# A change to a kernel

A Trainium2 kernel in raw Bass. Each change is traced through the code before it is run; then its result is given, and at the end why.

## The inputs

From the reference program:

~~~python
kernel_name = 'mk_prb_d1_jaxref_r4_0c5936'
_drawn_inputs = setup_inputs
def setup_inputs(seed: int=0):
    np.random.seed(seed)
    _w = jnp.asarray
    def _L0_attn_setup():
        import jax, jax.numpy as jnp
        import numpy as np
        HIDDEN = 512
        KEY = 512
        EPS = 1e-05
        key = jax.random.key(seed)
        k1, k2, k3 = jax.random.split(key, 3)
        B, S = (4, 512)
        x = jax.random.normal(k1, (B, S, HIDDEN), dtype=jnp.float32)
        bq = 1.0 / np.sqrt(HIDDEN)
        qkv = jax.random.uniform(k2, (HIDDEN, KEY * 3), minval=-bq, maxval=bq, dtype=jnp.float32)
        bo = 1.0 / np.sqrt(KEY)
        o_proj = jax.random.uniform(k3, (KEY, HIDDEN), minval=-bo, maxval=bo, dtype=jnp.float32)
        gamma = jnp.ones((HIDDEN,), dtype=jnp.float32)
        beta = jnp.zeros((HIDDEN,), dtype=jnp.float32)
        return {'x': x, 'qkv': qkv, 'o_proj': o_proj, 'gamma': gamma, 'beta': beta}
    _L0_attn_in = _L0_attn_setup()
    def _L0_ffn_setup():
        import jax, jax.numpy as jnp
        import numpy as np
        def _sparsify_2to4(h):
            B, S, I = h.shape
            g = h.reshape(B, S, I // 4, 4)
            a = jnp.abs(g)
            _, idx = jax.lax.top_k(a, 2)
            pos = jnp.arange(4)
            mask = (pos == idx[..., 0:1]) | (pos == idx[..., 1:2])
            return (g * mask.astype(g.dtype)).reshape(B, S, I)
        key = jax.random.key(seed)
        k1, k2, k3, k4 = jax.random.split(key, 4)
        B, S, H, I = (4, 512, 512, 2048)
        x = jax.random.normal(k1, (B, S, H), dtype=jnp.float32)
        w_gate = jax.random.normal(k2, (H, I), dtype=jnp.float32) / np.sqrt(H)
        w_up = jax.random.normal(k3, (H, I), dtype=jnp.float32) / np.sqrt(H)
        w_down = jax.random.normal(k4, (I, H), dtype=jnp.float32) / np.sqrt(I)
        return {'x': x, 'w_gate': w_gate, 'w_up': w_up, 'w_down': w_down}
    _L0_ffn_in = _L0_ffn_setup()
    _d = {'L0_attn_x': _L0_attn_in['x'], 'L0_attn_qkv': _L0_attn_in['qkv'], 'L0_attn_o_proj': _L0_attn_in['o_proj'], 'L0_attn_gamma': _L0_attn_in['gamma'], 'L0_attn_beta': _L0_attn_in['beta'], 'L0_ffn_w_gate': _L0_ffn_in['w_gate'], 'L0_ffn_w_up': _L0_ffn_in['w_up'], 'L0_ffn_w_down': _L0_ffn_in['w_down']}
    _x0 = _d['L0_attn_x']
    _d['L0_attn_x'] = jax.random.normal(jax.random.fold_in(jax.random.key(seed), 1), (1, 2048, 512), dtype=_x0.dtype)
    del _x0
    return _d
def setup_inputs(seed=0):
    import zlib
    import numpy as np
    out = dict(_drawn_inputs(seed))
    spreads = {'L0_attn_gamma': (1.0, 0.6), 'L0_attn_beta': (0.0, 0.526)}
    factors = {'L0_attn_qkv': 3.124, 'L0_attn_o_proj': 2.993}
    for name, (base, spread) in spreads.items():
        noise = np.random.default_rng([zlib.crc32(name.encode()), seed]).standard_normal(out[name].shape)
        drawn = base * np.exp(spread * noise) if base else spread * noise
        out[name] = jnp.asarray(drawn.astype(out[name].dtype))
    for name, factor in factors.items():
        out[name] = (out[name] * factor).astype(out[name].dtype)
    return out
~~~

## The kernel

This version passes the check below. Parts that the changes do not touch are left out, as marked.

~~~python
import concourse.bass as bass
from concourse import mybir
from contextlib import ExitStack
ALU = mybir.AluOpType
ACT = mybir.ActivationFunctionType
AX = mybir.AxisListType
F32 = mybir.dt.float32
F32R = mybir.dt.float32r
BF16 = mybir.dt.bfloat16
P = 128
W = 512
EPS = 1e-5
MASKED = -3.0e38
A11, A12, A22, S3, S1, S2, S4 = range(7)
B11, B21, B22, T1, T2, T3, T4 = range(7)
NOP = 7
def attention_ffn(nc, x, x_t, qkv_t, o_proj, gamma, beta, w_units, w_down, out):
    _, S, D = x.shape
    KT = D // P
    NT = S // P
    NCH = S // W
    TC = W // P
    G = 4
    NJ = w_down.shape[0] // (G * P)
    SCALE = float(D) ** -0.5
# ... lines 26 to 33 left out
    row_stats_dram = nc.dram_tensor("row_stats", (NCH, 4, TC, P), F32, kind="Internal").ap()
    xn_dram = nc.dram_tensor("xn_t", (NCH, KT, P, W), F32, kind="Internal").ap()
    resid_dram = nc.dram_tensor("resid", (NT, P, D), F32, kind="Internal").ap()
    NQ = 2 * NJ
    NWU = NQ * 4
    NDU = NJ * 2
    NU = NWU + NDU
    wop_dram = nc.dram_tensor("w_operands", (NWU, P, 2 * NOP * P), F32, kind="Internal").ap()
    dwop_dram = nc.dram_tensor("down_operands", (NJ, 2, P, 2 * 2 * D), F32, kind="Internal").ap()
    def fills(kind, n):
        return [(kind, n, k) for k in range(KT)]
    qk, vo = fills("qk_weight", 0), fills("vo_weight", 0)
    xh, z, v = ([fills(kind, c) for c in range(NCH)] for kind in ("xh", "z", "v"))
    x_stats, x_rstd, x_scale, xh_pre, row_turn, xw_load, row_store, row_spread, xt_load, xn_store = (
        [(kind, c, 0) for c in range(NCH)] for kind in ("x_stats", "x_rstd", "x_scale", "xh_pre", "row_turn", "xw_load", "row_store",
                                                        "row_spread", "xt_load", "xn_store"))
# ... lines 50 to 60 left out
    before = {7: [z[2][0], *z[2][1:4]]}
# ... lines 62 to 90 left out
    def key_tiles(i):
        return [range(g, min(g + TC, i + 1)) for g in range(0, i + 1, TC)]
    RUNS = ((0, 24), (24, NU))
    def passes(step):
        kind, n, _ = step
        if kind in ("qk_weight", "vo_weight", "z", "v"):
            return 12
        if kind in ("scores", "attend"):
            return 3 * (n + 1)
        return 0
    def paced(a, b, run):
        first, last = run
        total, count = sum(passes(step) for step in steps[a:b]), last + 2 - first
        placed, gone, done = [], 0, 0
        for step in steps[a:b]:
            placed.append(step)
            gone += passes(step)
            while done < count and done * total < gone * count:
                placed.append(("unit", first + done, run is RUNS[1]))
                done += 1
        return placed
# ... lines 112 to 114 left out
    HEAD = 2
    turn_no, prod_no, split_no, group_no = {}, {}, {}, {}
    def groups_of(kind, i):
        ng = len(key_tiles(i))
        return range(0, min(HEAD, ng)) if kind == "head" else range(HEAD, ng)
# ... lines 120 to 122 left out
        elif kind in ("head", "attend"):
# ... lines 124 to 129 left out
        elif kind in ("qk_weight", "vo_weight", "z", "v"):
            prod_no[kind, n, k] = len(prod_no)
            split_no[kind, n, k] = len(split_no)
    PROD_RING, TURN_RING, PT_RING, STAGES = 4, 3, 2, 4
    with ExitStack() as ctx:
        def sem(name):
            return ctx.enter_context(nc.semaphore(name))
        KB = 1024
        base = (nc.sbuf_base + 31) // 32 * 32
        def at(name, offset, shape, dt):
            return nc.alloc_sbuf_tensor_at(name, shape, dt, offset=base + offset)
        bank = [ctx.enter_context(nc.psum_tensor(f"bank{b}", [P, W], F32)) for b in range(8)]
# ... lines 142 to 161 left out
        def stages(name, inside, shape, dt):
            return [[at(f"{name}{run}{s}", (o + inside) * KB, shape, dt) for s, o in enumerate(places)]
                    for run, places in enumerate(((24, 56, 88, 120), (128, 136, 144, 152)))]
# ... lines 165 to 172 left out
        acc = at("acc", 96 * KB, [P, 2 * TC, D], F32)
# ... lines 174 to 184 left out
        def small(name, cols, dt=F32):
            o = small_end[0]
            n = 1
            for c in cols:
                n *= c
            small_end[0] += (4 * n + 31) // 32 * 32
            return at(name, o, [P, *cols], dt)
# ... lines 192 to 204 left out
        affine_loaded = sem("affine_loaded")
        xw_loaded, xt_loaded = sem("xw_loaded"), [sem(f"xt_loaded{c}") for c in range(NCH)]
        row_stat_stored, spread_loaded = sem("row_stat_stored"), sem("spread_loaded")
        xn_stored = [sem(f"xn_stored{c}") for c in range(NCH)]
        w_loaded = [[sem(f"{m}_loaded{k}") for k in range(KT)] for m in ("wq", "wk", "wv", "wo")]
        w_hi_ready = [sem(f"{m}_hi_ready") for m in ("wq", "wk", "wv", "wo")]
        w_ready = [sem(f"{m}_ready") for m in ("wq", "wk", "wv", "wo")]
        wv_early_ready = sem("wv_early_ready")
        resid_stored = sem("resid_stored")
        rows_loaded = [sem("rows_loaded0"), sem("rows_loaded1")]
        consts_ready, pool_step = sem("consts_ready"), sem("pool_step")
        stats_ready, rstd_ready, rstd2_ready, scale_ready = sem("stats_ready"), sem("rstd_ready"), sem("rstd2_ready"), sem("scale_ready")
        rows_wide_ready, rows_turned, rows_copied = sem("rows_wide_ready"), sem("rows_turned"), sem("rows_copied")
        xn_ready, xh_scaled, xh_affine, xh_hi_ready, xh_ready = (sem(n) for n in ("xn_ready", "xh_scaled", "xh_affine", "xh_hi_ready", "xh_ready"))
        turn_full, turn_hi, turn_free = sem("turn_full"), sem("turn_hi"), sem("turn_free")
        prod_full, prod_hi, prod_free = sem("prod_full"), sem("prod_hi"), sem("prod_free")
        vec_step = sem("vec_step")
        max_ready, exp_ready, group_attended, rows_ready = sem("max_ready"), sem("exp_ready"), sem("group_attended"), sem("rows_ready")
        unit_loaded, unit_stored = [sem(f"unit_loaded{s}") for s in range(STAGES)], [sem(f"unit_stored{s}") for s in range(STAGES)]
        unit_step, unit_summed, unit_hi, unit_lo = sem("unit_step"), sem("unit_summed"), sem("unit_hi"), sem("unit_lo")
        X_loaded = [sem(f"X_loaded{o}") for o in (0, 1, 2)] + [sem("X_loaded_b12")]
        X_summed, X_hi_ready, X_ready = sem("X_summed"), sem("X_hi_ready"), sem("X_ready")
        wset_loaded = [sem("wset0_loaded"), sem("wset1_loaded")]
        dw_loaded, acc_loaded, out_stored = sem("dw_loaded"), sem("acc_loaded"), sem("out_stored")
        full = [sem("gate_full"), sem("up_full")]
        kept = [sem("gate_kept"), sem("up_kept")]
        summed = [sem("gate_summed"), sem("up_summed")]
        silu_ready, hid_ready, mag_ready = sem("silu_ready"), sem("hid_ready"), sem("mag_ready")
        pick_step, picked, hs_hi_ready, hs_ready = sem("pick_step"), sem("picked"), sem("hs_hi_ready"), sem("hs_ready")
        down_full, added = sem("down_full"), sem("added")
        PICK = 11
        X_ORDER = (B11, B21, T2, T3, T1, B22, T4)
        F_P1, F_P2, F_P6, F_P7, F_P5, F_P3, F_P4, FILLS = 1, 2, 3, 4, 5, 6, 7, 7
        N_Q = 2 * NQ
        ND = N_Q
        block = ctx.enter_context(nc.Block())
        def w_raw(m, k):
            return (raw if m < 2 else first_raw)[:, m % 2, k * W:(k + 1) * W]
        def pool_splits(m, k):
            return m == 2 and k in (0, KT - 1)
        def split_done(m, k):
            if pool_splits(m, k):
                return wv_early_ready, 1 if k == 0 else 2
            return w_ready[m], k if m == 2 else k + 1
        def is_down(u):
            return u >= NWU
        def run_of(u):
            return RUNS[1] if u >= RUNS[1][0] else RUNS[0]
        def in_run(u, run):
            return RUNS[run][0] <= u < RUNS[run][1]
        def stage_of(buffers, u):
            return buffers[0 if u < RUNS[0][1] else 1][u % STAGES]
        last_turn = {i: turn_no["probs", i, len(key_tiles(i)) - 1] + 1 for i in range(NT)}
        def a_tile(n, r):
            return hid_a[(2 * n + r) % 6]
        def b_tile(n, r):
            return hid_b[(2 * n + r) % 8]
        def unit_of(d, r):
            n = 2 * (d // 2) + r // 2
            return a_tile(n, r % 2) if d % 2 == 0 else b_tile(n, r % 2)
        down_half = [*range(ND - 2), ND - 1, ND - 2]
        def mag_at(i):
            return mag if i < ND - 2 else last_mag[i - (ND - 2)]
        def hs_hi_at(i):
            return hs_hi if i < ND - 2 else last_hi[i - (ND - 2)]
        def hs_lo_at(i):
            return hs_lo if i < ND - 2 else last_lo[i - (ND - 2)]
        def a_free(n):
            return G * (2 * ((n - 3) // 2) + 1) if n >= 3 else 0
        def b_free(n):
            return G * (2 * ((n - 4) // 2) + 2) if n >= 4 else 0
        @block.sync
        def _(sp):
            for k in range(KT):
                for m in (0, 1):
                    sp.dma_start(w_raw(m, k), qkv_tiles[m, k]).then_inc(w_loaded[m][k], 16)
            sp.dma_start(xw[:], x_chunks[0]).then_inc(xw_loaded, 16)
            sp.dma_start(gamma_t[:], gamma).then_inc(affine_loaded, 16)
            sp.dma_start(beta_t[:], beta).then_inc(affine_loaded, 16)
            for k in range(KT):
# ... lines 285 to 294 left out
            def load_unit(u):
                s = u % STAGES
                if u == 0:
                    sp.wait_ge(prod_full, prod_no["qk_weight", 0, KT - 1] + 1)
                    sp.wait_ge(rows_turned, 4)
                if u == RUNS[1][0]:
                    sp.wait_ge(prod_full, prod_no["z", NCH - 1, KT - 1] + 1)
# ... lines 302 to 308 left out
            def store_unit(u):
                s = u % STAGES
                sp.wait_ge(unit_lo, u + 1)
                if is_down(u):
                    dst = dwop_dram[(u - NWU) // 2, (u - NWU) % 2].rearrange("p (h x) -> p h x", h=2)
                    sp.dma_start(dst[:, 0, :], stage_of(d_hi, u)[:].bitcast(F32).rearrange("p r d -> p (r d)")).then_inc(unit_stored[s], 16)
                    sp.dma_start(dst[:, 1, :], stage_of(d_lo, u)[:].bitcast(F32).rearrange("p r d -> p (r d)")).then_inc(unit_stored[s], 16)
                else:
                    dst = wop_dram[u].rearrange("p (h x) -> p h x", h=2)
                    sp.dma_start(dst[:, 0, :], stage_of(u_hi, u)[:].bitcast(F32).rearrange("p o i -> p (o i)")).then_inc(unit_stored[s], 16)
                    sp.dma_start(dst[:, 1, :], stage_of(u_lo, u)[:].bitcast(F32).rearrange("p o i -> p (o i)")).then_inc(unit_stored[s], 16)
            def load_X(p, o, k0, c):
                sp.dma_start(X_raw[o][:], xn_dram[c, k0:k0 + 2].rearrange("k p w -> p k w")).then_inc(X_loaded[3 if o == T3 else o], 16)
            def load_set(n):
                q = n % NQ
                for m in range(4):
                    sp.dma_start(wset[n % 2][:, m, :, :, :].bitcast(F32).rearrange("p h o i -> p (h o i)"),
                                 wop_dram[4 * q + m]).then_inc(wset_loaded[n % 2], 16)
            def load_down(j):
                for h in range(2):
                    sp.dma_start(dw[:, h, :, :, :].bitcast(F32).rearrange("p s r d -> p (s r d)"), dwop_dram[j % NJ, h]).then_inc(dw_loaded, 16)
# ... lines 330 to 375 left out
        def _(pool):
            nc.gpsimd.memset(ident[:], 0.0).then_inc(pool_step, 1)
            nc.gpsimd.memset(causal[:], 0.0).then_inc(pool_step, 1)
            nc.gpsimd.memset(neg_half[:], -0.5).then_inc(pool_step, 1)
            pool.wait_ge(pool_step, 3)
            nc.gpsimd.affine_select(out=ident[:], in_=ident[:], compare_op=ALU.not_equal, fill=1.0, base=0,
                                    pattern=[[-1, P]], channel_multiplier=1).then_inc(consts_ready, 1)
            nc.gpsimd.affine_select(out=causal[:], in_=causal[:], compare_op=ALU.is_ge, fill=MASKED, base=0,
                                    pattern=[[-1, P]], channel_multiplier=1).then_inc(consts_ready, 1)
            done = 3
            def small_step(ins):
                nonlocal done
                done += 1
                ins.then_inc(pool_step, 1)
                pool.wait_ge(pool_step, done)
            for kind, n, k in steps:
                if kind == "x_rstd":
                    own = slice(n * TC, (n + 1) * TC)
                    pool.wait_ge(stats_ready, n + 1)
                    var, rstd = mean_var[:, own, 1], row_stat[:, n, 0, :, 0]
                    small_step(nc.gpsimd.tensor_scalar(var_eps[:, own], var, EPS, None, ALU.add))
                    nc.gpsimd.tensor_tensor(rstd, var_eps[:, own], neg_half[:], ALU.pow).then_inc(rstd_ready, 1)
                    pool.wait_ge(rstd_ready, n + 1)
                    small_step(nc.gpsimd.tensor_tensor(scaled_var[:, own], var, rstd, ALU.mult))
                    small_step(nc.gpsimd.tensor_tensor(norm_var[:, own], scaled_var[:, own], rstd, ALU.mult))
                    small_step(nc.gpsimd.tensor_scalar(norm_var_eps[:, own], norm_var[:, own], EPS, None, ALU.add))
                    nc.gpsimd.tensor_tensor(rstd2[:, own], norm_var_eps[:, own], neg_half[:], ALU.pow).then_inc(rstd2_ready, 1)
                elif kind == "split" and pool_splits(n, k):
                    pool.wait_ge(w_hi_ready[n], k + 1)
                    nc.gpsimd.tensor_tensor(turned[n][1][:, k, :], w_raw(n, k), turned[n][0][:, k, :].bitcast(F32),
                                            ALU.subtract).then_inc(wv_early_ready, 1)
                elif kind == "unit":
                    if in_run(n, k) and not is_down(n):
                        s, t = n % STAGES, stage_of(u_raw, n)
                        pool.wait_ge(unit_loaded[s], 16 * (n // STAGES + 1))
                        nc.gpsimd.tensor_tensor(t[:, S1, :], t[:, S3, :], t[:, A22, :], ALU.add).then_inc(unit_step, 1)
                        pool.wait_ge(unit_step, 3 * n + 1)
                        nc.gpsimd.tensor_tensor(t[:, S2, :], t[:, S1, :], t[:, A11, :], ALU.subtract).then_inc(unit_step, 1)
                        nc.gpsimd.tensor_tensor(t[:, S3, :], t[:, A11, :], t[:, S3, :], ALU.subtract).then_inc(unit_step, 1)
                        pool.wait_ge(unit_step, 3 * n + 3)
                        nc.gpsimd.tensor_tensor(t[:, S4, :], t[:, A12, :], t[:, S2, :], ALU.subtract).then_inc(unit_summed, 1)
                    u = n - 1
                    if in_run(u, k):
                        pool.wait_ge(unit_hi, u + 1)
                        if is_down(u):
                            nc.gpsimd.tensor_tensor(stage_of(d_lo, u)[:], stage_of(d_raw, u)[:], stage_of(d_hi, u)[:].bitcast(F32),
                                                    ALU.subtract).then_inc(unit_lo, 1)
                        else:
                            nc.gpsimd.tensor_tensor(stage_of(u_lo, u)[:], stage_of(u_raw, u)[:], stage_of(u_hi, u)[:].bitcast(F32),
                                                    ALU.subtract).then_inc(unit_lo, 1)
            for d in range(ND):
                for r in range(G):
                    pool.wait_ge(hs_hi_ready, G * d + r + 1)
                    nc.gpsimd.tensor_tensor(hs_lo_at(d)[r][:], unit_of(down_half[d], r)[:], hs_hi_at(d)[:, r, :].bitcast(F32),
                                            ALU.subtract).then_inc(hs_ready, 1)
        @block.tensor
        def _(pe):
            def three(dst, pairs, **flags):
                for n, ((l_hi, l_lo), (r_hi, r_lo)) in enumerate(pairs):
                    pe.matmul(dst, l_hi, r_hi, start=(n == 0 and flags.get("first", True)), stop=False)
                    pe.matmul(dst, l_hi, r_lo, start=False, stop=False)
                    last = pe.matmul(dst, l_lo, r_hi, start=False, stop=(n == len(pairs) - 1 and flags.get("last", True)))
                return last
            def bank_of_product(no):
                if no >= PROD_RING:
                    pe.wait_ge(prod_free, no - PROD_RING + 1)
                return prod_bank[no % PROD_RING]
            def cols(t, k, a, b):
                return t[0][:, k, a:b], t[1][:, k, a:b]
            def product(kind, n, k, lhs, a, rhs, width=W):
                no = prod_no[kind, n, k]
                three(bank_of_product(no)[:, 0:width], [(cols(lhs, q, a, a + P), cols(rhs, q, 0, width)) for q in range(KT)]
                      ).then_inc(prod_full, 1)
            def turn_rows(n):
                no = turn_no["row_turn", n]
                if no >= TURN_RING:
                    pe.wait_ge(turn_free, no - TURN_RING + 1)
                pe.wait_ge(xn_ready, 2)
                pe.wait_ge(scale_ready, n + 1)
                pe.transpose(turn_bank[no % TURN_RING][0:4 * TC, 0:P], row_stat[:, n, :, :, :].rearrange("p v t o -> p (v t o)"),
                             ident[:]).then_inc(turn_full, 1)
            def turn_probs(n, g):
                no = turn_no["probs", n, g]
                dst_bank = turn_bank[no % TURN_RING]
                if no >= TURN_RING:
                    pe.wait_ge(turn_free, no - TURN_RING + 1)
                for b, t in enumerate(key_tiles(n)[g]):
                    last = pe.transpose(dst_bank[:, b * P:(b + 1) * P], raw[:, n % 2, t * P:(t + 1) * P], ident[:])
                last.then_inc(turn_full, 1)
            def attend_group(n, g):
                keys, slot = key_tiles(n)[g], group_no[n, g] % PT_RING
                pe.wait_ge(turn_free, turn_no["probs", n, g] + 1)
                three(o_bank[:], [((pT_hi[:, slot, b * P:(b + 1) * P], pT_lo[:, slot, b * P:(b + 1) * P]),
                                   (v_hi[g][:, b, :], v_lo[g][:, b, :])) for b, t in enumerate(keys)],
                      first=(g == 0), last=(g == len(key_tiles(n)) - 1)).then_inc(group_attended, 1)
# ... lines 471 to 533 left out
            def block_product(m, n, w_op, x_op, dst, first):
                for kt in range(2):
                    u = wset[n % 2][:, 2 * m + kt, :, w_op, :]
                    x_hi, x_lo = X_hi[x_op][:, kt, :], X_lo[x_op][:, kt, :]
                    pe.matmul(dst[:], u[:, 0, :], x_hi, start=(first and kt == 0), stop=False, skip_group_check=True)
                    pe.matmul(dst[:], u[:, 0, :], x_lo, start=False, stop=False, skip_group_check=True)
                    last = pe.matmul(dst[:], u[:, 1, :], x_hi, start=False, stop=(kt == 1), skip_group_check=True)
                last.then_inc(full[m], 1)
            def gate_up(n):
                X, Y, Z = bank[0:2], bank[2:4], bank[4:6]
                new_X = n % NQ == 0
                def X_wait(i):
                    if new_X:
                        pe.wait_ge(X_ready, NOP * (n // NQ) + i + 1)
                pe.wait_ge(wset_loaded[n % 2], 64 * (n // 2 + 1))
                X_wait(0)
                if n:
                    pe.wait_ge(silu_ready, 4 * (n - 1) + 3)
                block_product(0, n, A11, B11, X[0], True)
                if n:
                    pe.wait_ge(hid_ready, 4 * (n - 1) + 3)
                block_product(1, n, A11, B11, X[1], True)
                X_wait(1)
                for m in range(2):
                    if n:
                        pe.wait_ge(summed[m], 3 * (n - 1) + 1)
                    block_product(m, n, A12, B21, Y[m], True)
                X_wait(2)
# ... lines 562 to 565 left out
                for m in range(2):
                    if n:
                        pe.wait_ge(summed[m], 3 * (n - 1) + 3)
                    block_product(m, n, S3, T3, Z[m], True)
                X_wait(4)
                for m in range(2):
                    pe.wait_ge(kept[m], 3 * n + 2)
                    block_product(m, n, S1, T1, X[m], False)
                X_wait(5)
                for m in range(2):
                    pe.wait_ge(kept[m], 3 * n + 3)
                    block_product(m, n, S4, B22, X[m], False)
                X_wait(6)
                for m in range(2):
                    pe.wait_ge(summed[m], 3 * n + 2)
                    block_product(m, n, A22, T4, Z[m], False)
            def down(d):
                if d % 2 == 0:
                    pe.wait_ge(dw_loaded, 32 * (d // 2 + 1))
                for t in range(TC):
                    no = TC * d + t
                    if no >= 2:
                        pe.wait_ge(added, no - 1)
                    for r in range(G):
                        if t == 0:
                            pe.wait_ge(hs_ready, G * d + r + 1)
                        dst = bank[6 + no % 2][:]
                        s_hi, s_lo = hs_hi_at(d)[:, r, t * P:(t + 1) * P], hs_lo_at(d)[r][:, t * P:(t + 1) * P]
                        d_h, d_l = dw[:, r // 2, 0, r % 2, :], dw[:, r // 2, 1, r % 2, :]
                        pe.matmul(dst, s_hi, d_h, start=(r == 0), stop=False)
                        pe.matmul(dst, s_hi, d_l, start=False, stop=False)
                        last = pe.matmul(dst, s_lo, d_h, start=False, stop=(r == G - 1))
                    last.then_inc(down_full, 1)
            for n in range(N_Q + 2):
                if n < N_Q:
                    gate_up(n)
                if n == 1:
                    pe.wait_ge(rows_ready, NT)
                if n >= 2:
                    down(n - 2)
        @block.scalar
        def _(act):
            def exponentials(n):
                act.wait_ge(max_ready, n + 1)
                probs = raw[:, n % 2, 0:(n + 1) * P]
                nc.scalar.activation(probs, probs, ACT.Exp, bias=neg_max[:, n % 2:n % 2 + 1], scale=SCALE,
                                     accum_out=row_sum[:, n:n + 1]).then_inc(exp_ready, 1)
            def probs_hi(n, g):
                no, gno = turn_no["probs", n, g], group_no[n, g]
                act.wait_ge(turn_full, no + 1)
                if gno >= PT_RING:
                    act.wait_ge(group_attended, gno - PT_RING + 1)
                width = len(key_tiles(n)[g]) * P
                nc.scalar.copy(pT_hi[:, gno % PT_RING, 0:width], turn_bank[no % TURN_RING][:, 0:width]).then_inc(turn_hi, 1)
            def X_loads():
                act.wait_ge(prod_full, len(prod_no))
                for c in range(2):
                    act.wait_ge(xn_stored[c], 32)
                for o, k0, c in ((B11, 0, 0), (T3, 0, 1), (B22, 2, 1), (B21, 2, 0)):
                    act.dma_start(X_raw[o][:], xn_dram[c, k0:k0 + 2].rearrange("k p w -> p k w")).then_inc(X_loaded[3 if o == T3 else o], 16)
            def X_halves(p):
                for i, o in enumerate(X_ORDER):
                    if o in (B11, B21, B22):
                        act.wait_ge(X_loaded[o], 16 * (p + 1))
                    else:
                        act.wait_ge(X_summed, 4 * p + {T1: 1, T2: 2, T4: 3, T3: 4}[o])
                    if p:
                        act.wait_ge(full[1], FILLS * (NQ - 1) + i + 1)
                    nc.scalar.copy(X_hi[o][:], X_raw[o][:]).then_inc(X_hi_ready, 1)
            affines = 0
            exp_done = set()
            for kind, n, k in steps:
# ... lines 638 to 651 left out
                elif kind in ("qk_weight", "vo_weight", "z", "v"):
# ... lines 653 to 657 left out
                    if (kind, n, k) == ("v", NCH - 1, 0):
                        act.wait_ge(xn_ready, 2 * NCH)
                    nc.scalar.copy(dst[:, k, :], prod_bank[no % PROD_RING][:]).then_inc(prod_hi, 1)
                elif kind == "unit" and in_run(n - 1, k):
                    u = n - 1
                    if is_down(u):
                        act.wait_ge(unit_loaded[u % STAGES], 16 * (u // STAGES + 1))
                        nc.scalar.copy(stage_of(d_hi, u)[:], stage_of(d_raw, u)[:]).then_inc(unit_hi, 1)
                    else:
                        act.wait_ge(unit_summed, u + 1)
                        nc.scalar.copy(stage_of(u_hi, u)[:], stage_of(u_raw, u)[:]).then_inc(unit_hi, 1)
                elif kind == "xw_load":
                    act.wait_ge(stats_ready, n)
                    act.dma_start(xw[:], x_chunks[n]).then_inc(xw_loaded, 16)
                elif kind == "row_store":
                    act.wait_ge(rows_copied, n)
                    act.dma_start(row_stats_dram[n].rearrange("v t p -> (v t) p"), rows_turned_t[0:4 * TC, :]).then_inc(row_stat_stored, 16)
                elif kind == "row_spread":
                    act.wait_ge(row_stat_stored, 16 * n)
                    if n == 2:
                        act.wait_ge(xn_ready, 2 * n)
                    if n == NCH - 1:
                        for s in range(STAGES):
                            act.wait_ge(unit_stored[s], 32 * ((RUNS[0][1] - 1 - s) // STAGES + 1))
                    act.dma_start(spread[n][:], row_stats_dram[n].rearrange("v t p -> v (t p)").partition_broadcast(P)).then_inc(spread_loaded, 16)
                elif kind == "xt_load":
                    act.wait_ge(stats_ready, NCH)
                    for h in range(2):
# ... lines 686 to 711 left out
            X_halves(0)
            def snapshot(m, n, fill, src, dst, wait_hid, wait_hs):
                act.wait_ge(full[m], FILLS * n + fill)
                if wait_hid:
                    act.wait_ge(hid_ready, wait_hid)
                if wait_hs:
                    act.wait_ge(hs_ready, wait_hs)
                nc.scalar.copy(dst[:], src[:]).then_inc(kept[m], 1)
            def magnitude(i, r):
                nc.scalar.activation(mag_at(i)[:, r, :], unit_of(down_half[i], r)[:], ACT.Abs).then_inc(mag_ready, 1)
            def kept_hi(i):
                for r in range(G):
                    act.wait_ge(picked, G * i + r + 1)
                    nc.scalar.copy(hs_hi_at(i)[:, r, :], unit_of(down_half[i], r)[:]).then_inc(hs_hi_ready, 1)
            def last_silu(n):
                act.wait_ge(summed[0], 3 * n + 3)
                nc.scalar.activation(g_sum[1][:], g_sum[1][:], ACT.Silu).then_inc(silu_ready, 1)
            for n in range(N_Q):
                i = n - 2
                if i >= 0:
                    act.wait_ge(down_full, TC * i)
                    for r in range(G):
                        if r % 2 == 0:
                            act.wait_ge(hid_ready, 4 * (2 * (i // 2) + r // 2 + 1))
                        magnitude(i, r)
                snapshot(0, n, F_P1, bank[0], g_sum[0], 4 * (n - 1) + 1 if n else 0, 0)
                snapshot(1, n, F_P1, bank[1], a_tile(n, 0), 0, a_free(n))
                act.wait_ge(summed[0], 3 * n + 1)
                nc.scalar.activation(g_sum[0][:], g_sum[0][:], ACT.Silu).then_inc(silu_ready, 1)
                snapshot(0, n, F_P6, bank[0], g_sum[1], 4 * (n - 1) + 4 if n else 0, 0)
                snapshot(1, n, F_P6, bank[1], a_tile(n, 1), 0, 0)
# ... lines 743 to 746 left out
                if i >= 0:
                    kept_hi(i)
                act.wait_ge(summed[0], 3 * n + 2)
                nc.scalar.activation(g_sum[2][:], g_sum[2][:], ACT.Silu).then_inc(silu_ready, 1)
                act.wait_ge(full[0], FILLS * n + F_P3)
                if n:
                    act.wait_ge(hid_ready, 4 * (n - 1) + 3)
                nc.scalar.activation(g_sum[3][:], bank[0][:], ACT.Silu).then_inc(silu_ready, 1)
                if n < N_Q - 1:
                    last_silu(n)
                if n == NQ - 1:
                    X_halves(1)
            act.wait_ge(hid_ready, 4 * (N_Q - 1))
            act.wait_ge(full[1], FILLS * (N_Q - 1))
            magnitude(ND - 2, 0)
            magnitude(ND - 2, 1)
            act.wait_ge(hid_ready, 4 * (N_Q - 1) + 2)
            magnitude(ND - 2, 3)
            act.wait_ge(hid_ready, 4 * (N_Q - 1) + 3)
            magnitude(ND - 2, 2)
            last_silu(N_Q - 1)
            act.wait_ge(hid_ready, 4 * N_Q)
            act.wait_ge(full[1], FILLS * N_Q)
            for r in range(G):
                magnitude(ND - 1, r)
            kept_hi(ND - 2)
            kept_hi(ND - 1)
        @block.vector
        def _(dve):
            made = [0]
            def step(ins):
                made[0] += 1
                ins.then_inc(vec_step, 1)
                return made[0]
            def probs_lo(n, g):
                no = turn_no["probs", n, g]
                width, slot = len(key_tiles(n)[g]) * P, group_no[n, g] % PT_RING
                dve.wait_ge(turn_hi, group_no[n, g] + 1)
                nc.vector.tensor_tensor(pT_lo[:, slot, 0:width], turn_bank[no % TURN_RING][:, 0:width], pT_hi[:, slot, 0:width].bitcast(F32),
                                        ALU.subtract).then_inc(turn_free, 1)
            def row_over(c, row):
                src = row_bank[row][:].rearrange("p (o w) -> p o w", o=1) if c == 0 else spread[c][:, row:row + 1, :]
                return src.broadcast_to((P, 2, W))
            def X_sum(p, dst, a, b):
                nc.vector.tensor_tensor(X_raw[dst][:], X_raw[a][:], X_raw[b][:], ALU.subtract).then_inc(X_summed, 1)
            def X_lo_half(p, i):
                o = X_ORDER[i]
                dve.wait_ge(X_hi_ready, NOP * p + i + 1)
                nc.vector.tensor_tensor(X_lo[o][:], X_raw[o][:], X_hi[o][:].bitcast(F32), ALU.subtract).then_inc(X_ready, 1)
            def X_first(p):
                dve.wait_ge(X_loaded[B11], 16 * (p + 1))
                dve.wait_ge(X_loaded[3], 16 * (p + 1))
                if p:
                    dve.wait_ge(full[1], FILLS * (NQ - 1) + F_P5)
                X_sum(p, T1, T3, B11)
            def X_second(p):
                dve.wait_ge(X_loaded[B22], 16 * (p + 1))
                dve.wait_ge(X_summed, 4 * p + 1)
                X_sum(p, T2, B22, T1)
            def X_third(p):
                dve.wait_ge(X_loaded[B21], 16 * (p + 1))
                dve.wait_ge(X_summed, 4 * p + 2)
                if p:
                    dve.wait_ge(full[1], FILLS * (NQ - 1) + F_P4)
                X_sum(p, T4, B21, T2)
            def X_fourth(p):
                X_sum(p, T3, B22, T3)
            for kind, n, k in steps:
# ... lines 815 to 824 left out
                elif kind == "x_stats":
                    dve.wait_ge(vec_step, stats_made)
                    for t in range(TC):
                        last = nc.vector.bn_aggr(mean_var[:, n * TC + t, :], stats[:, t, :])
                    last.then_inc(stats_ready, 1)
                elif kind == "x_scale":
                    dve.wait_ge(rstd2_ready, n + 1)
# ... lines 832 to 841 left out
                elif kind == "x_rows":
                    dve.wait_ge(scale_ready, 1)
                    for row in (2, 3, 0, 1):
                        nc.vector.tensor_scalar(rows_wide[:, row, :, :], row_stat[:, 0, row, :, :].broadcast_to((P, TC, P)), 1.0, None,
                                                ALU.mult).then_inc(rows_wide_ready, 1)
                elif kind == "xh_pre":
                    dve.wait_ge(xt_loaded[n], 32)
                    if n:
                        dve.wait_ge(spread_loaded, 16 * n)
                    else:
                        dve.wait_ge(rows_turned, 2)
                    for h in range(2):
                        part = xh_raw[n][:, 2 * h:2 * h + 2, :]
                        done = step(nc.vector.tensor_tensor(part, xt_raw[n][h][:], row_over(n, 2), ALU.mult))
                        dve.wait_ge(vec_step, done)
                        nc.vector.tensor_tensor(part, part, row_over(n, 3), ALU.add).then_inc(xh_scaled, 1)
                elif kind == "xn":
                    if n == 0:
                        dve.wait_ge(rows_turned, 4)
                    t = xt_raw[n][k]
                    done = step(nc.vector.tensor_tensor(t[:], t[:], row_over(n, 0), ALU.mult))
                    dve.wait_ge(vec_step, done)
                    nc.vector.tensor_tensor(t[:], t[:], row_over(n, 1), ALU.add).then_inc(xn_ready, 1)
                elif kind == "row_turn":
                    no = turn_no[kind, n]
                    dve.wait_ge(turn_full, no + 1)
                    if n >= 2:
                        dve.wait_ge(row_stat_stored, 16 * (n - 1))
                    nc.vector.tensor_copy(rows_turned_t[0:4 * TC, :], turn_bank[no % TURN_RING][0:4 * TC, 0:P]).then_inc(turn_free, 1)
                    dve.wait_ge(turn_free, no + 1)
                    dve.sem_inc(rows_copied, 1)
                elif kind == "xh":
                    dve.wait_ge(xh_hi_ready, KT * n + k + 1)
                    nc.vector.tensor_tensor(xT_lo[n][:, k, :], xh_raw[n][:, k, :], xT_hi[n][:, k, :].bitcast(F32),
                                            ALU.subtract).then_inc(xh_ready, 1)
                elif kind in ("qk_weight", "vo_weight", "z", "v"):
                    no = prod_no[kind, n, k]
                    dst_hi, dst_lo = {"qk_weight": (mu_hi, mu_lo), "vo_weight": (vo_hi, vo_lo), "z": (zg_hi, zg_lo),
                                      "v": (v_hi[n], v_lo[n])}[kind]
                    dve.wait_ge(prod_hi, split_no[kind, n, k] + 1)
                    if (kind, n, k) == ("v", NCH - 1, 0):
                        dve.wait_ge(xn_stored[n], 32)
                    nc.vector.tensor_tensor(dst_lo[:, k, :], prod_bank[no % PROD_RING][:], dst_hi[:, k, :].bitcast(F32),
                                            ALU.subtract).then_inc(prod_free, 1)
                elif kind == "scores":
                    groups, slot, parts = key_tiles(n), n % 2, 0
# ... lines 888 to 891 left out
                    for g, keys in enumerate(groups):
# ... lines 893 to 896 left out
                        if full_w:
# ... lines 898 to 900 left out
                            if g < len(groups) - 1:
                                last.then_inc(prod_free, 1)
                    diagonal = raw[:, slot, n * P:(n + 1) * P]
                    nc.vector.tensor_tensor(diagonal, src[:, full_w:full_w + P], causal[:], ALU.add).then_inc(prod_free, 1)
                    dve.wait_ge(prod_free, prod_no[kind, n, len(groups) - 1] + 1)
                    done = step(nc.vector.reduce_max(part_max[:, slot, parts:parts + 1], diagonal, AX.X))
# ... lines 907 to 915 left out
                elif kind == "attend":
# ... lines 917 to 933 left out
                    nc.vector.scalar_tensor_tensor(out=rows[:, slot, :], in0=o_bank[:], scalar=inv_sum[:, n:n + 1],
                                                   in1=rows[:, slot, :], op0=ALU.mult, op1=ALU.add).then_inc(rows_ready, 1)
            def add_sum(m, n, src, fill, dst, snaps):
                dve.wait_ge(full[m], FILLS * n + fill)
                dve.wait_ge(kept[m], 3 * n + snaps)
                nc.vector.tensor_tensor(dst[:], src[:], dst[:], ALU.add).then_inc(summed[m], 1)
            def hidden(n, result, sums, silu, up):
                dve.wait_ge(silu_ready, 4 * n + result)
                if sums:
                    dve.wait_ge(summed[1], 3 * n + sums)
                nc.vector.tensor_tensor(up[:], silu[:], up[:], ALU.mult).then_inc(hid_ready, 1)
            def add_down(i, t):
                no, d = TC * i + t, down_half[i]
                tile = (d % 2) * TC + t
                if i % NQ < 2 and t == 0:
                    dve.wait_ge(acc_loaded, 16 * (i // NQ + 1))
                dve.wait_ge(down_full, no + 1)
                nc.vector.tensor_tensor(acc[:, tile, :], bank[6 + no % 2][:], acc[:, tile, :], ALU.add).then_inc(added, 1)
            def first_beats(i):
                dve.wait_ge(mag_ready, G * (i + 1))
                m = mag_at(i)
                nc.vector.tensor_tensor(beats_a[:], m[:, 0:G:2, :], m[:, 1:G:2, :], ALU.is_ge).then_inc(pick_step, 1)
                nc.vector.tensor_tensor(beats_b[:], m[:, 0:2, :], m[:, 2:4, :], ALU.is_ge).then_inc(pick_step, 1)
            def last_beats(i):
                m = mag_at(i)
                nc.vector.tensor_tensor(beats_c[:, 0, :], m[:, 0, :], m[:, 3, :], ALU.is_ge).then_inc(pick_step, 1)
                nc.vector.tensor_tensor(beats_c[:, 1, :], m[:, 1, :], m[:, 2, :], ALU.is_ge).then_inc(pick_step, 1)
            def count_beats(i):
                picks = i * PICK
                dve.wait_ge(pick_step, picks + 4)
                nc.vector.tensor_tensor(pair_sum[:], beats_b[:], beats_c[:], ALU.add).then_inc(pick_step, 1)
                dve.wait_ge(pick_step, picks + 5)
                nc.vector.tensor_tensor(beats_b[:, 0, :], beats_b[:, 0, :], beats_c[:, 1, :], ALU.add).then_inc(pick_step, 1)
                nc.vector.tensor_tensor(beats_b[:, 1, :], beats_b[:, 1, :], beats_c[:, 0, :], ALU.add).then_inc(pick_step, 1)
                dve.wait_ge(pick_step, picks + 7)
                nc.vector.tensor_tensor(pair_sum[:, 0, :], pair_sum[:, 0, :], beats_a[:, 0, :], ALU.add).then_inc(pick_step, 1)
                nc.vector.tensor_tensor(pair_sum[:, 1, :], pair_sum[:, 1, :], beats_a[:, 0, :], ALU.subtract).then_inc(pick_step, 1)
                nc.vector.tensor_tensor(beats_b[:, 0, :], beats_a[:, 1, :], beats_b[:, 0, :], ALU.subtract).then_inc(pick_step, 1)
                nc.vector.tensor_tensor(beats_b[:, 1, :], beats_b[:, 1, :], beats_a[:, 1, :], ALU.add).then_inc(pick_step, 1)
                dve.wait_ge(pick_step, picks + PICK)
            def keep(i, r):
                wins, bound, rule = ((pair_sum[:, 0, :], 2.0, ALU.is_ge), (pair_sum[:, 1, :], 1.0, ALU.is_ge),
                                     (beats_b[:, 0, :], 0.0, ALU.is_ge), (beats_b[:, 1, :], 1.0, ALU.is_le))[r]
                h = unit_of(down_half[i], r)
                nc.vector.scalar_tensor_tensor(out=h[:], in0=wins, scalar=bound, in1=h[:], op0=rule, op1=ALU.mult).then_inc(picked, 1)
            def last_block(n):
                add_sum(0, n, bank[4], F_P4, g_sum[1], 3)
                add_sum(1, n, bank[5], F_P4, a_tile(n, 1), 3)
                hidden(n, 4, 3, g_sum[1], a_tile(n, 1))
            for n in range(N_Q):
# ... lines 984 to 1001 left out
                hidden(n, 2, 2, g_sum[2], b_tile(n, 1))
                dve.wait_ge(full[1], FILLS * n + F_P3)
                dve.wait_ge(silu_ready, 4 * n + 3)
                if b_free(n):
                    dve.wait_ge(hs_ready, b_free(n))
                if n == 1:
                    dve.wait_ge(resid_stored, 16 * NT)
                nc.vector.tensor_tensor(b_tile(n, 0)[:], g_sum[3][:], bank[1][:], ALU.mult).then_inc(hid_ready, 1)
                if n < N_Q - 1:
                    last_block(n)
# ... lines 1012 to 1017 left out
                    X_fourth(1)
                    dve.wait_ge(X_summed, 8)
                    X_lo_half(1, 0)
                    add_down(i, 2)
                    X_lo_half(1, 1)
                    X_lo_half(1, 2)
                    add_down(i, 3)
                    for o in range(3, NOP):
                        X_lo_half(1, o)
                elif picks and n < N_Q - 1:
                    for t in range(TC):
                        add_down(i, t)
            i = ND - 3
            first_beats(i + 1)
            last_block(N_Q - 1)
            last_beats(i + 1)
            add_down(i, 0)
            count_beats(i + 1)
            keep(i + 1, 0)
            add_down(i, 1)
            for r in range(1, G):
                keep(i + 1, r)
            add_down(i, 2)
            dve.wait_ge(picked, G * (i + 2))
            first_beats(i + 2)
            add_down(i, 3)
            last_beats(i + 2)
            count_beats(i + 2)
            for r in range(G):
                keep(i + 2, r)
            for t in range(TC):
                add_down(i + 1, t)
            for t in range(TC):
                add_down(i + 2, t)
INPUTS = ["L0_attn_x", "x_t", "L0_attn_qkv", "L0_attn_o_proj", "L0_attn_gamma", "L0_attn_beta",
          "w_units", "L0_ffn_w_down"]
def kernel(**inputs):
    import numpy as np
    import concourse.bacc as bacc
    from concourse.bass_utils import run_bass_kernel_spmd
    given = {name: np.asarray(a) for name, a in inputs.items()}
    x = given["L0_attn_x"]
    def unit_blocks(w):
        blocks = w.reshape(2, 2, P, 4, P, 2, 2).transpose(3, 5, 1, 2, 6, 0, 4)
        return np.stack([blocks[:, :, :, :, 0, 0], blocks[:, :, :, :, 0, 1], blocks[:, :, :, :, 1, 1], blocks[:, :, :, :, 1, 0]], axis=4)
# ... lines 1063 to 1075 left out
    for name in INPUTS:
        a = np.ascontiguousarray(laid[name])
        arrays[name] = a
        args.append(nc.dram_tensor(name, a.shape, mybir.dt.from_np(a.dtype), kind="ExternalInput").ap())
    result = nc.dram_tensor("result", x.shape, F32, kind="ExternalOutput").ap()
# ... lines 1081 to 1084 left out
~~~

## The check

Each version is built for the chip and then run in the instruction-level simulator with its race detector on. The run must end, and the outputs must be finite and agree with the reference within bounds. A version can fail by a data race, a semaphore race, a deadlock, NaN or inf, wrong values, a read of memory that it has not written, or a refusal by the build. The simulator fills memory that was never written with NaN and refuses most reads of bytes that still belong to an earlier tile.

## Change 1, to the kernel above

~~~diff
--- before.py
+++ after.py
@@ -214,7 +214,7 @@
         rows_loaded = [sem("rows_loaded0"), sem("rows_loaded1")]
         consts_ready, pool_step = sem("consts_ready"), sem("pool_step")
         stats_ready, rstd_ready, rstd2_ready, scale_ready = sem("stats_ready"), sem("rstd_ready"), sem("rstd2_ready"), sem("scale_ready")
-        rows_wide_ready, rows_turned, rows_copied = sem("rows_wide_ready"), sem("rows_turned"), sem("rows_copied")
+        rows_wide_ready, rows_turned = sem("rows_wide_ready"), sem("rows_turned")
         xn_ready, xh_scaled, xh_affine, xh_hi_ready, xh_ready = (sem(n) for n in ("xn_ready", "xh_scaled", "xh_affine", "xh_hi_ready", "xh_ready"))
         turn_full, turn_hi, turn_free = sem("turn_full"), sem("turn_hi"), sem("turn_free")
         prod_full, prod_hi, prod_free = sem("prod_full"), sem("prod_hi"), sem("prod_free")
@@ -231,6 +231,7 @@
         summed = [sem("gate_summed"), sem("up_summed")]
         silu_ready, hid_ready, mag_ready = sem("silu_ready"), sem("hid_ready"), sem("mag_ready")
         pick_step, picked, hs_hi_ready, hs_ready = sem("pick_step"), sem("picked"), sem("hs_hi_ready"), sem("hs_ready")
+        last_hs_ready = sem("last_hs_ready")
         down_full, added = sem("down_full"), sem("added")
         PICK = 11
         X_ORDER = (B11, B21, T2, T3, T1, B22, T4)
@@ -269,6 +270,8 @@
             return hs_hi if i < ND - 2 else last_hi[i - (ND - 2)]
         def hs_lo_at(i):
             return hs_lo if i < ND - 2 else last_lo[i - (ND - 2)]
+        def down_bank(i, t):
+            return bank[((6, 7, 2, 3), (0, 1, 4, 5), (6, 7, 2, 3))[i - (ND - 3)][t] if i >= ND - 3 else 6 + (TC * i + t) % 2]
         def a_free(n):
             return G * (2 * ((n - 3) // 2) + 1) if n >= 3 else 0
         def b_free(n):
@@ -423,7 +426,7 @@
                         else:
                             nc.gpsimd.tensor_tensor(stage_of(u_lo, u)[:], stage_of(u_raw, u)[:], stage_of(u_hi, u)[:].bitcast(F32),
                                                     ALU.subtract).then_inc(unit_lo, 1)
-            for d in range(ND):
+            for d in range(ND - 2):
                 for r in range(G):
                     pool.wait_ge(hs_hi_ready, G * d + r + 1)
                     nc.gpsimd.tensor_tensor(hs_lo_at(d)[r][:], unit_of(down_half[d], r)[:], hs_hi_at(d)[:, r, :].bitcast(F32),
@@ -579,18 +582,34 @@
                 for m in range(2):
                     pe.wait_ge(summed[m], 3 * n + 2)
                     block_product(m, n, A22, T4, Z[m], False)
-            def down(d):
-                if d % 2 == 0:
-                    pe.wait_ge(dw_loaded, 32 * (d // 2 + 1))
-                for t in range(TC):
-                    no = TC * d + t
+            def bank_free(i, t):
+                no, last = TC * i + t, N_Q - 1
+                if i < ND - 3 or (i == ND - 3 and t < 2):
                     if no >= 2:
                         pe.wait_ge(added, no - 1)
+                elif i == ND - 3:
+                    pe.wait_ge(summed[t - 2], 3 * last + 1)
+                elif i == ND - 2:
+                    if t == 0:
+                        pe.wait_ge(silu_ready, 4 * last + 3)
+                    elif t == 1:
+                        pe.wait_ge(hid_ready, 4 * last + 3)
+                    else:
+                        pe.wait_ge(summed[t - 2], 3 * last + 3)
+                else:
+                    pe.wait_ge(added, TC * (ND - 3) + t + 1)
+            def down(i):
+                if i % 2 == 0:
+                    pe.wait_ge(dw_loaded, 32 * (i // 2 + 1))
+                for t in range(TC):
+                    bank_free(i, t)
+                    dst = down_bank(i, t)[:]
                     for r in range(G):
-                        if t == 0:
-                            pe.wait_ge(hs_ready, G * d + r + 1)
-                        dst = bank[6 + no % 2][:]
-                        s_hi, s_lo = hs_hi_at(d)[:, r, t * P:(t + 1) * P], hs_lo_at(d)[r][:, t * P:(t + 1) * P]
+                        if t == 0 and i < ND - 2:
+                            pe.wait_ge(hs_ready, G * i + r + 1)
+                        elif t == 0:
+                            pe.wait_ge(last_hs_ready, G * (i - (ND - 2)) + r + 1)
+                        s_hi, s_lo = hs_hi_at(i)[:, r, t * P:(t + 1) * P], hs_lo_at(i)[r][:, t * P:(t + 1) * P]
                         d_h, d_l = dw[:, r // 2, 0, r % 2, :], dw[:, r // 2, 1, r % 2, :]
                         pe.matmul(dst, s_hi, d_h, start=(r == 0), stop=False)
                         pe.matmul(dst, s_hi, d_l, start=False, stop=False)
@@ -670,7 +689,7 @@
                     act.wait_ge(stats_ready, n)
                     act.dma_start(xw[:], x_chunks[n]).then_inc(xw_loaded, 16)
                 elif kind == "row_store":
-                    act.wait_ge(rows_copied, n)
+                    act.wait_ge(turn_free, turn_no["row_turn", n] + 1)
                     act.dma_start(row_stats_dram[n].rearrange("v t p -> (v t) p"), rows_turned_t[0:4 * TC, :]).then_inc(row_stat_stored, 16)
                 elif kind == "row_spread":
                     act.wait_ge(row_stat_stored, 16 * n)
@@ -764,12 +783,13 @@
             magnitude(ND - 2, 3)
             act.wait_ge(hid_ready, 4 * (N_Q - 1) + 3)
             magnitude(ND - 2, 2)
+            act.wait_ge(full[1], FILLS * N_Q)
+            for r in range(G - 1):
+                magnitude(ND - 1, r)
+            kept_hi(ND - 2)
             last_silu(N_Q - 1)
             act.wait_ge(hid_ready, 4 * N_Q)
-            act.wait_ge(full[1], FILLS * N_Q)
-            for r in range(G):
-                magnitude(ND - 1, r)
-            kept_hi(ND - 2)
+            magnitude(ND - 1, G - 1)
             kept_hi(ND - 1)
         @block.vector
         def _(dve):
@@ -868,8 +888,6 @@
                     if n >= 2:
                         dve.wait_ge(row_stat_stored, 16 * (n - 1))
                     nc.vector.tensor_copy(rows_turned_t[0:4 * TC, :], turn_bank[no % TURN_RING][0:4 * TC, 0:P]).then_inc(turn_free, 1)
-                    dve.wait_ge(turn_free, no + 1)
-                    dve.sem_inc(rows_copied, 1)
                 elif kind == "xh":
                     dve.wait_ge(xh_hi_ready, KT * n + k + 1)
                     nc.vector.tensor_tensor(xT_lo[n][:, k, :], xh_raw[n][:, k, :], xT_hi[n][:, k, :].bitcast(F32),
@@ -947,8 +965,10 @@
                 tile = (d % 2) * TC + t
                 if i % NQ < 2 and t == 0:
                     dve.wait_ge(acc_loaded, 16 * (i // NQ + 1))
+                if i == ND - 2:
+                    dve.wait_ge(added, no - TC + 1)
                 dve.wait_ge(down_full, no + 1)
-                nc.vector.tensor_tensor(acc[:, tile, :], bank[6 + no % 2][:], acc[:, tile, :], ALU.add).then_inc(added, 1)
+                nc.vector.tensor_tensor(acc[:, tile, :], down_bank(i, t)[:], acc[:, tile, :], ALU.add).then_inc(added, 1)
             def first_beats(i):
                 dve.wait_ge(mag_ready, G * (i + 1))
                 m = mag_at(i)
@@ -1027,24 +1047,33 @@
                 elif picks and n < N_Q - 1:
                     for t in range(TC):
                         add_down(i, t)
+            def kept_lo(i, r):
+                dve.wait_ge(hs_hi_ready, G * i + r + 1)
+                nc.vector.tensor_tensor(hs_lo_at(i)[r][:], unit_of(down_half[i], r)[:], hs_hi_at(i)[:, r, :].bitcast(F32),
+                                        ALU.subtract).then_inc(last_hs_ready, 1)
             i = ND - 3
             first_beats(i + 1)
-            last_block(N_Q - 1)
             last_beats(i + 1)
-            add_down(i, 0)
             count_beats(i + 1)
             keep(i + 1, 0)
-            add_down(i, 1)
             for r in range(1, G):
                 keep(i + 1, r)
-            add_down(i, 2)
+                kept_lo(i + 1, r - 1)
+            kept_lo(i + 1, G - 1)
+            last_block(N_Q - 1)
+            add_down(i, 0)
+            add_down(i, 1)
             dve.wait_ge(picked, G * (i + 2))
             first_beats(i + 2)
-            add_down(i, 3)
             last_beats(i + 2)
             count_beats(i + 2)
-            for r in range(G):
+            keep(i + 2, 0)
+            for r in range(1, G):
                 keep(i + 2, r)
+                kept_lo(i + 2, r - 1)
+            kept_lo(i + 2, G - 1)
+            add_down(i, 2)
+            add_down(i, 3)
             for t in range(TC):
                 add_down(i + 1, t)
             for t in range(TC):
~~~

### Trace

1. Hunks in order.
 - `rows_copied` is dropped from the semaphores and `last_hs_ready` is added.
 - `down_bank(i, t)` is added: banks (6,7,2,3), (0,1,4,5), (6,7,2,3) for the last three downs, otherwise 6 or 7.
 - The Pool low-half loop is shortened to `range(ND - 2)`.
 - PE gets `bank_free`; `down` takes its bank from `down_bank` and waits on `last_hs_ready` for the last two downs.
 - ACT `row_store` waits on `turn_free` instead of `rows_copied`.
 - In the ACT tail, three magnitudes of the last pick and `kept_hi(ND - 2)` move ahead of `last_silu`.
 - DVE `row_turn` loses a self wait and a `sem_inc`.
 - `add_down` gets a wait on `added` at ND-2 and reads `down_bank`.
 - The DVE tail gets `kept_lo` and moves `last_block` and the adds.

2. Constants. `w_down` has 2048 rows, so NJ = 4, NQ = 8, N_Q = ND = 16. `down_half` ends 13, 15, 14 at i = 13, 14, 15. PE runs `gate_up(15)`, then down(13), down(14), down(15).

3. Can `row_store` pass before its copy is done? The copy carries `.then_inc(turn_free, 1)`, and DVE's own old wait was `turn_free >= no + 1`, the same value. The printed increments of `turn_free` are in `probs_lo` and `row_turn`, both on DVE, whose queue is strict FIFO. PE already uses this numbering for its ring. The store of n therefore follows copy n. The next overwrite of `rows_turned_t` waits `row_stat_stored >= 16 * (n - 1)`, so copy 2 follows store 1 and copy 3 follows store 2. The assignment of `turn_no` is in left-out lines. No printed line still names `rows_copied`.

4. Down(13) banks. For t=0, no=52 waits `added >= 51`; adds up to no=50, the last user of bank 6, are then done. For t=1, `added >= 52` covers no=51 on bank 7. For t=2 and 3 the banks are 2 and 3, the Y banks, and the waits are `summed[0] >= 46` and `summed[1] >= 46`. `gate_up` reuses Y under `summed[m] >= 3 * (n - 1) + 1`, which is the same event one trip on. The printed fills send only the A12/B21 product to Y. Part of `gate_up` is left out and is not guessed at.

5. Down(14) banks. Bank 0 waits `silu_ready >= 63`. The Silu increments for n=15 are g_sum[0] 61, g_sum[2] 62, and the read of `bank[0]` 63, so the last reader is covered. Bank 1 waits `hid_ready >= 63`, the multiply that reads `bank[1]`. Banks 4 and 5 wait `summed[m] >= 48`, the two `add_sum` calls in `last_block(15)`. The accumulation groups there are finished on PE earlier in program order, so `start=(r == 0)` clears nothing that is still needed.

6. Down(15) banks. The wait is `added >= 52 + t + 1`: 53 for bank 6, 54 for bank 7, 55 for bank 2, 56 for bank 3. These are exactly the adds of down(13) from the same four banks. `add_down` reads through the same `down_bank`, and `down_full` still counts 4i+t+1.

7. Are the accumulator tiles ordered? i=13 and i=14 both have odd d, so both use tiles 4..7. PE no longer waits for the preceding add, and the Trainium skill says the DRAIN does not make a same-engine read-after-write safe. The new line waits `added >= no - TC + 1`: for t=0, no=56 gives 53, which is add (13,0); for t=3, 56 is add (13,3). i=15 uses tiles 0..3, last written at i=12; its `down_full >= 61 + t` follows PE's wait on `added >= 53 + t`, which includes i=12. i=13 follows i=11 (last no 47) through `added >= 51` on PE. All three are ordered.

8. Magnitudes. `magnitude(14, *)` reads `unit_of(15, r)`: b tiles (14,0), (14,1), (15,0), (15,1), under `hid_ready` 60, 62, 63, unchanged. The moved `magnitude(15, 0..2)` reads a_tile(14,0), a_tile(14,1), a_tile(15,0). Their last writer is the first hidden of n=15, value 61, and ACT has already waited 63. Only a_tile(15,1) needs 64, and `magnitude(15, 3)` stays behind that wait. `mag_ready` reaches 60 and then 64 in the same queue.

9. Buffers `last_mag[1]`, `last_hi[0]`, `last_lo[0]` are now written without `hid_ready >= 64`. Do they share bytes with something that `last_block` uses? Their allocation is left out. The wait kept is `full[1] >= 112`, the final matmul of `gate_up(15)`, which finishes every reader of both `wset` buffers and the X halves. `kept_lo` waits on `hs_hi_ready`, and ACT issued those copies after that same wait, so `last_lo` inherits it. `g_sum[1]`, a_tile(15,1) and banks 4 and 5 are all that `last_block` touches, and no printed line puts the last buffers there. This stays a residual doubt.

10. `kept_lo(14, r)` waits `hs_hi_ready >= 57 + r`. ACT's copy waited `picked >= 57 + r`, so the in-place result of `keep` is complete before DVE reads it back. PE waits `last_hs_ready >= r + 1`, then `4 + r + 1` for i=15; eight increments come from DVE alone. The high half is ordered through DVE's wait. The subtract matches Pool's old operands, is legal on VectorE, and writes SBUF.

11. Pool stops at d=13, so `hs_ready` ends at 56. Remaining printed users: `a_free(15)` = 4·13 = 52, `b_free(15)` = 4·12 = 48, down(13) = 56. None asks for more. SP's left-out lines cannot be checked.

12. Do pick temporaries survive? `first_beats(14)` waits `mag_ready >= 60`; ACT made those magnitudes after `kept_hi(13)`, which waited `picked >= 56`, so `keep(13)` is done with `pair_sum` and `beats_b`. `first_beats(15)` follows `picked >= 60`. `count_beats` waits on 11i+4, +5, +7, +11 as before.

13. Does the new order cycle? DVE: beats(14) needs only mag 60. `kept_lo(14,0)` needs ACT past `full[1] >= 112`. PE's last fill needs `summed[m] >= 47`, which the second add of the n=15 loop gives before the tail. PE's down(12) is before `gate_up(15)`; its adds precede the tail, as the tail starts at i=13. `kept_hi(14)` then runs with `picked` 57..60, and DVE alternates keep r with low half r-1, so each is available.

14. `last_block` next needs `full` 112 and `kept` 48, both present; its first add releases `last_silu` at `summed[0] >= 48`, and silu 64 releases the fourth hidden. `add_down(13,0)` and (13,1) need down(13), which waits on Pool, `added` 51 and 52, and for t=2,3 `summed` 46. ACT gives mag 64 after hid 64; beats(15), `kept_hi(15)` and `kept_lo(15)` follow. Adds (13,2) and (13,3) then free down(15). PE's down(14) needs nothing later than `last_block`. `dw` for j=7 can need down(13) complete, which waits on none of the late adds. No cycle is found.

15. Weighing. Every moved bank and tile has its last reader named by a wait. The riskiest new access is the add of i=14 into accumulator tiles 4..7, closed by `dve.wait_ge(added, no - TC + 1)`; next is down(14) in banks 0, 1, 4, 5, closed by `bank_free`. The remaining doubt is the unseen placement of the last buffers. The forecast is a pass.

Verdict before the run: it passes the check (chance of passing: 87 in 100).

### Result

The version passed the check. It also gave the right result on a Trainium2 chip.

## Why change 1 passed

A near version failed with a data race:

~~~text
RaceCondition: Single-core race (core 0)
READ(acc_167) without proper synchronization with prior op WRITE(acc_167) which is DVE instruction #834, but this READ is only synchronized with DVE instructions through #831.
Prior Instruction I-8301 : DVE TensorTensor wait:S[down_full]>=55 out=[dt.float32@acc_167_set+3072:[[4096, 128], [1, 512]]] in=[dt.float32@bank2_set:[[512, 128], [1, 512]], dt.float32@acc_167_set+3072:[[4096, 128], [1, 512]]] op=AluOpType.add  update:S[added]++1
[cut]
~~~

From that version to this one:

~~~diff
--- before.py
+++ after.py
@@ -966,4 +966,6 @@
                 if i % NQ < 2 and t == 0:
                     dve.wait_ge(acc_loaded, 16 * (i // NQ + 1))
+                if i == ND - 2:
+                    dve.wait_ge(added, no - TC + 1)
                 dve.wait_ge(down_full, no + 1)
                 nc.vector.tensor_tensor(acc[:, tile, :], down_bank(i, t)[:], acc[:, tile, :], ALU.add).then_inc(added, 1)
~~~

The weakest place is the pair of add passes at `i == ND - 2` and `i == ND - 3`. There `down_half` gives 15 and 13, both odd, so both update `acc` tiles 4 to 7. Formerly PE's `pe.wait_ge(added, no - 1)` carried the order through `down_full`. With down(14) in banks 0, 1, 4, 5, `bank_free` waits there on Silu, hidden and summed counts, so `down_full` no longer implies the earlier add. The new `dve.wait_ge(added, no - TC + 1)` restores it: 53, 54, 55, 56 for t = 0 to 3.

The near version lacks only that wait. Its message names the prior write: `S[down_full]>=55` is no = 54, hence i = 13, t = 2; `bank2_set` is `down_bank(13, 2)`; offset 3072 is tile 6 of 512 columns. The unsynchronized reader is not printed in full; it is likely add (14, 2), the next user of tile 6. Instruction #831 is likely `keep(i + 2, 3)`, reached through `picked`, ACT's high half and the `hs_hi_ready` wait of the last `kept_lo`. Adds (13, 0) and (13, 1) precede it, so tiles 4 and 5 were covered already.

The rule, that a DVE read needs proper synchronization with a prior DVE write of the same bytes, comes from the message. The Trainium skill also calls same-engine read-after-write unsafe, but says one intervening op removed the measured staleness; three stand here.

The trace in hindsight. The forecast was right. Step 7 decided it: the same odd-tile overlap, the PE wait that no longer helps, and the closing counts 53 to 56. Step 9 left the placement of the last buffers open; the run without a race settles it for the checker, and the right result on the chip is consistent with that. Steps 3, 4, 11 and 13 leaned partly on left-out lines (`turn_no`, part of `gate_up`, SP's waits, the second add of the n=15 loop), and the pass bears them out. Step 7 treats all four tiles alike, while the near run likely shows only t = 2 and t = 3 depending on the new wait.

To carry over. When accumulation steps move to separate PSUM banks and the matmul no longer waits for the previous add, check whether two adds into the same SBUF accumulator tile lost their only semaphore path, even on one engine.
